# A change to a kernel

A Trainium2 kernel in raw Bass. Each change is traced through the code before it is run; then its result is given, and at the end why.

## The inputs

From the reference program:

~~~python
kernel_name = 'mk_flamingo_gated_d2_seqx_r4_5cc3b9'
~~~

The reference program's inputs, by name, type and shape:

~~~text
x: float32 [2, 1024, 256]
ctx_1024: float32 [2, 77, 256]
fside_Bx16xSxS2_0: float32 [2, 16, 1024, 77]
mask_BxS2_bf0: bool [2, 77]
g_xattn: float32 [2]
g_ffn: float32 [2]
L0_xattn_wq: float32 [256, 256]
L0_xattn_bq: float32 [256]
L0_xattn_wk: float32 [256, 256]
L0_xattn_bk: float32 [256]
L0_xattn_wv: float32 [256, 256]
L0_xattn_bv: float32 [256]
L0_xattn_wo: float32 [256, 256]
L0_xattn_bo: float32 [256]
L0_ffn_gate_w: float32 [8, 256]
L0_ffn_gate_b: float32 [8]
L0_ffn_expert_bias: float32 [8]
L0_ffn_w1: float32 [8, 256, 1024]
L0_ffn_b1: float32 [8, 1024]
L0_ffn_w2: float32 [8, 1024, 256]
L0_ffn_b2: float32 [8, 256]
L1_xattn_Wq: float32 [256, 256]
L1_xattn_bq: float32 [256]
L1_xattn_Wk: float32 [256, 256]
L1_xattn_bk: float32 [256]
L1_xattn_Wv: float32 [256, 256]
L1_xattn_bv: float32 [256]
L1_xattn_Wo: float32 [256, 256]
L1_xattn_bo: float32 [256]
L1_ffn_w_freq_real: float32 [256, 256]
L1_ffn_w_freq_imag: float32 [256, 256]
L1_ffn_bias: float32 [256]
~~~

## The kernel

This version passes the check below. Parts that the changes do not touch are left out, as marked.

~~~python
from contextlib import ExitStack
import concourse.bass as bass
from concourse import mybir
ALU = mybir.AluOpType
ACT = mybir.ActivationFunctionType
AX_X = mybir.AxisListType.X
F32 = mybir.dt.float32
U32 = mybir.dt.uint32
I32 = mybir.dt.int32
U8 = mybir.dt.uint8
P = 128
B, S, D = 2, 1024, 256
KEYS = 77
HEADS, HD = 16, 16
NJ = S // P
NT = B * NJ
DC = D // P
QH = 4
QK = QH * KEYS
UH = 8
UK = UH * KEYS
NW = 5
TW = -(-UK // NW)
UP = NW * TW
WH = 3
HV = HD + 1
FIRST_HEAD = [min(w * TW // KEYS, UH - WH) for w in range(NW)]
NE, FF = 8, 1024
# ... lines 29 to 32 left out
LAG_POST = 9
# ... lines 34 to 45 left out
def flamingo_kernel(nc, a, out):
    with ExitStack() as ctx:
        def sb(name, shape, dt=F32):
            return ctx.enter_context(nc.sbuf_tensor(name, shape, dt))
        def sem(name):
            return ctx.enter_context(nc.semaphore(name))
# ... lines 52 to 54 left out
        wide = sb("wide", [P, B * HEADS * NJ * KEYS])
        x_sb = sb("x_sb", [P, NT, D])
        s_sb = sb("s_sb", [P, 4, UP])
# ... lines 58 to 61 left out
        on_sb = sb("on_sb", [P, B, D])
        oT_sb = sb("oT_sb", [P, B, DC, P])
        b2t_sb = sb("b2t_sb", [P, D])
        kbd = sb("kbd", [P, DC, B, QH, KEYS])
        vblk = sb("vblk", [P, B, NW, DC, WH, HV])
# ... lines 67 to 71 left out
        mx_sb = sb("mx_sb", [P, 4, 8])
        rs_sb = sb("rs_sb", [P, HEADS])
        no_key = sb("no_key", [P, NT])
        in_st, in_mv = sb("in_st", [P, B, 6]), sb("in_mv", [P, B, 2])
        in_ve, in_rs = sb("in_ve", [P, B]), sb("in_rs", [P, B])
        po_st, po_mv = sb("po_st", [P, B, 6]), sb("po_mv", [P, B, 2])
        po_ve, po_rs = sb("po_ve", [P, B]), sb("po_rs", [P, B])
        mean_all, rstd_all = sb("mean_all", [P, NT]), sb("rstd_all", [P, NT])
        logit = sb("logit", [P, NT, NE])
        power = sb("power", [P, 2])
        cols = sb("cols", [P, 8])
        tg = sb("tg", [P, 4])
        b1T = sb("b1T", [P, NE * FC])
        gwT = sb("gwT", [P, DC, NE])
        gb = sb("gb", [P, 2, NE])
        slot_u = sb("slot_u", [P, NT], U32)
        tile_e = sb("tile_e", [P, MT + 1], I32)
        last_w1 = (NE - 1) * DC * FF
        pen = w1_sb[:, last_w1:last_w1 + B * NJ * KEYS].rearrange("p (b j k) -> p b j k", b=B, j=NJ)
# ... lines 91 to 95 left out
        causal = w1_sb[:, st0 + 3072:st0 + 3072 + NJ * KEYS].rearrange("p (j k) -> p j k", j=NJ)
        padraw = w1_sb[:, st0 + 3712:st0 + 3712 + 64].bitcast(U8)[:, 0:B * KEYS].rearrange("p (b k) -> p b k", b=B)
        padrow = w1_sb[:, st0 + 3776:st0 + 3776 + B * KEYS].rearrange("p (b k) -> p b k", b=B)
        PAIR = B * HEADS * 2 * KEYS
        w2_sb = wide[:, 0:NE * FC * D]
        XN0 = NJ // 2 * PAIR - NT * D
        xn_all = wide[:, XN0:XN0 + NT * D].rearrange("p (t d) -> p t d", d=D)
        y_all = xn_all
        wk1, wv1 = mat(wide, (NE - 1) * FC * D), mat(wide, (NE - 1) * FC * D + 512)
        flat = s_sb[:, :, :].rearrange("p a c -> p (a c)")
        ptf = pt_sb[:, :, :].rearrange("p a c -> p (a c)")
        ctx_at = 4 * UP - B * D
        ctx_sb = flat[0:KEYS, ctx_at:ctx_at + B * D].rearrange("p (b d) -> p b d", b=B)
# ... lines 109 to 111 left out
        ctxT = ptf[:, 0:DC * B * CTX_COPIES * KEYS].rearrange("p (cb n) -> p cb n", cb=DC * B)
        kb_at = DC * B * CTX_COPIES * KEYS
        kb_sb = ptf[:, kb_at:kb_at + DC * B * KEYS].rearrange("p (c n) -> p c n", c=DC)
        wfr = on_sb[:, :, :]
# ... lines 116 to 122 left out
        s_pad = s_sb[:, :, UK:UP]
# ... lines 124 to 126 left out
        score_ps = ctx.enter_context(nc.psum_tensor("score_ps", [P, 2, 512], F32))
        pt_ps = ctx.enter_context(nc.psum_tensor("pt_ps", [P, 2, 512], F32))
        o_ps = ctx.enter_context(nc.psum_tensor("o_ps", [P, B, 512], F32))
        in_ps = ctx.enter_context(nc.psum_tensor("in_ps", [P, 512], F32))
        out_ps = ctx.enter_context(nc.psum_tensor("out_ps", [P, 512], F32))
# ... lines 132 to 136 left out
        x_in = [sem("x_in0"), sem("x_in1")]
        raw_in = [sem(f"raw_in{i}") for i in range(4)]
        bias_in = [sem(f"bias_in{i}") for i in range(NJ // 2)]
# ... lines 140 to 145 left out
        pads_ready, pen_made, pen_done = sem("pads_ready"), sem("pen_made"), sem("pen_done")
# ... lines 147 to 151 left out
        names = ("ctx_T ctx_ev k_done kbd_ready v_done v_ready in_st in_mv in_ve in_rs scored s_taken maxed "
                 "exp_done pt_done pt_ev pv_done rs_ready on_done oT_done oT_ev wo_done resid po_st po_mv "
                 "po_ve po_rs po_xn po_T po_ev po_done po_read xn_done xnT_done xnT_ev q_done q_ev xb_done").split()
        L = [{n: sem(f"{n}_{l}") for n in names} for l in range(2)]
        subbed, in_x, fb_done = sem("subbed"), sem("in_x"), sem("fb_done")
# ... lines 157 to 162 left out
        gathered = [sem(f"gathered{i}") for i in range(NJ)]
        y_ready, x_out = sem("y_ready"), sem("x_out")
        def wait(eng, s, value):
            if not isinstance(value, int) or value > 0:
                eng.wait_ge(s, value)
        def unit_on(j, k, back=0):
            return not isinstance(j, int) or 0 <= 4 * j + k - back < UNITS
        def tile_on(j, m):
            return not isinstance(j, int) or 0 <= m < NT
        def attention_steps(eng, body):
            for j in range(3):
                for k in range(4):
                    body(j, k)
            with eng.Fori(3, NJ - 1) as j:
                for k in range(4):
                    body(j, k)
            for step in range(4 * (NJ - 1), 2 * (NT - 1) + LAG_POST + 3):
                body(step // 4, step % 4)
        ident = cst[:, C_ID:C_ID + P]
        W = dict(q=a["L0_xattn_wq"], k=a["L0_xattn_wk"], v=a["L0_xattn_wv"], o=a["L0_xattn_wo"])
        x_v = a["x"].rearrange("b (p j) d -> p b j d", j=NJ)
        out_v = out.rearrange("b (p j) d -> p b j d", j=NJ)
        bias_v = a["fside_Bx16xSxS2_0"].rearrange("b h (p j) k -> b p h (j k)", j=NJ)
        ctx_v = a["ctx_1024"].rearrange("b k d -> k b d")
        def bcast(row):
            return row.rearrange("(o n) -> o n", o=1).to_broadcast([P, row.shape[0]])
        def bias_heads(j, b, h0, n):
            at = (j // 2) * PAIR + b * HEADS * 2 * KEYS + h0 * 2 * KEYS
            v = wide[:, bass.ds(at, n * 2 * KEYS)].rearrange("p (h i k) -> p h i k", h=n, i=2)
            return v[:, :, bass.ds(j % 2, 1), :]
        def ptT(w):
            return pt_ps[0:TW, w // 4, w % 4 * P:(w % 4 + 1) * P]
        def at_most_tiles(j, count):
            return min(count, NT) if isinstance(j, int) else count
        block = ctx.enter_context(nc.Block())
        @block.sync
        def _(sp):
# ... lines 200 to 203 left out
            def load_bias(i):
                for b in range(B):
                    at = i * PAIR + b * HEADS * 2 * KEYS
                    sp.dma_start(wide[:, at:at + HEADS * 2 * KEYS].rearrange("p (h n) -> p h n", h=HEADS),
                                 bias_v[b, :, :, 2 * i * KEYS:2 * (i + 1) * KEYS]).then_inc(bias_in[i], 16)
            load_raw(0)
            load_raw(1)
            for i in range(2):
                part = slice(0, 2) if i == 0 else slice(2, NJ)
                for b in range(B):
                    xb = x_sb[:, b * NJ:(b + 1) * NJ, :]
                    sp.dma_start(xb[:, part, :], x_v[:, b, part, :]).then_inc(x_in[i], 16)
# ... lines 216 to 222 left out
            for i in range(2, NJ // 2):
# ... lines 224 to 231 left out
            sp.dma_start(xs_dram.rearrange("(r p) d -> p r d", p=P),
                         zero_sb.unsqueeze(1).to_broadcast([P, MT, D])).then_inc(zeroed, 16)
# ... lines 234 to 236 left out
            sp.wait_ge(L[0]["k_done"], 1)
            sp.wait_ge(L[0]["v_done"], B)
# ... lines 239 to 241 left out
            for i in range(NJ // 2):
                sp.wait_ge(bias_in[i], 16 * B)
                sp.sem_inc(bias_ready, 1)
            for e in range(NE - 1):
                last_pair = ((e + 1) * FC * D - 1) // PAIR
                sp.wait_ge(L[0]["s_taken"], 8 * (last_pair + 1))
                load_w2(e, w2_in)
            sp.wait_ge(L[0]["s_taken"], UNITS)
            sp.dma_start(wk1, a["L1_xattn_Wk"].rearrange("(c p) n -> p c n", c=DC)).then_inc(l1w_in, 16)
            sp.dma_start(wv1, a["L1_xattn_Wv"].rearrange("(c p) n -> p c n", c=DC)).then_inc(l1w_in, 16)
            sp.wait_ge(L[0]["pt_done"], UNITS)
# ... lines 253 to 255 left out
            sp.wait_ge(L[0]["wo_done"], NT)
# ... lines 257 to 260 left out
            sp.wait_ge(L[0]["po_done"], NT)
# ... lines 262 to 264 left out
            sp.wait_ge(L[1]["k_done"], 1)
            sp.wait_ge(L[1]["v_done"], B)
            sp.wait_ge(scattered, 16 * NT)
            def load_xs(t):
                wait(sp, xsT_done, t)
                sp.dma_start(xs_sb, xs_dram[bass.ds(t * P, P), :]).then_inc(xs_in, 16)
# ... lines 271 to 274 left out
            with sp.Fori(2, MT) as t:
                load_xs(t)
            for i in range(NJ):
                sp.wait_ge(gathered[i], 16 * B)
                sp.sem_inc(y_ready, B)
            with sp.Fori(0, NJ) as j:
                for b in range(B):
                    sp.wait_ge(L[1]["po_read"], 2 * j + b + 1)
                    sp.dma_start(out_v[:, b, bass.ds(j, 1), :], x_sb[:, bass.ds(b * NJ + j, 1), :]).then_inc(x_out, 16)
            sp.wait_ge(x_out, 16 * NT)
        @block.tensor
        def _(pe):
            def prepare(l):
                s = L[l]
                wk, wv = (wkT, wvT) if l == 0 else (wk1, wv1)
                pe.wait_ge(ctx_in if l == 0 else ctx1_in, 16)
                for c in range(DC):
                    for b in range(B):
                        at = (c * B + b) * KEYS
                        t = nc.tensor.transpose(score_ps[:, 1, at:at + KEYS], ctx_sb[:, b, c * P:(c + 1) * P],
                                                ident[0:KEYS, 0:KEYS])
# ... lines 296 to 301 left out
                for oc in range(DC):
                    for ic in range(DC):
                        t = nc.tensor.matmul(score_ps[:, 0, oc * B * KEYS:(oc + 1) * B * KEYS],
                                             wk[:, ic, oc * P:(oc + 1) * P], ctxT[:, ic * B:(ic + 1) * B, 0:KEYS],
# ... lines 306 to 324 left out
            def attend(l):
                s = L[l]
                def transpose_x(m, b):
                    pe.wait_ge(s["xn_done"], m + 1)
                    wait(pe, s["q_ev"], m)
# ... lines 330 to 346 left out
                if l == 0:
                    pe.wait_ge(s["kbd_ready"], QH)
                def step(j, k):
                    if unit_on(j, k):
# ... lines 351 to 353 left out
                        wait(pe, s["s_taken"], 4 * j + k)
# ... lines 355 to 359 left out
                        t.then_inc(s["scored"], 1)
                    if k % 2 == 0:
                        m, b = 2 * j + k // 2 - 3, (k // 2 + 1) % 2
                        if tile_on(j, m):
                            pe.wait_ge(s["on_done"], m + 1)
                            wait(pe, s["resid"], m)
# ... lines 366 to 370 left out
                            t.then_inc(s["oT_done"], 1)
# ... lines 372 to 374 left out
                    if unit_on(j, k, LAG_T):
                        k2 = (k - LAG_T) % 4
                        pe.wait_ge(s["exp_done"], 4 * j + k - LAG_T + 1)
                        wait(pe, s["pt_ev"], 4 * j + k - LAG_T)
                        for w in range(NW):
                            t = nc.tensor.transpose(ptT(w), s_sb[:, k2, w * TW:(w + 1) * TW], ident)
                        t.then_inc(s["pt_done"], 1)
                    if k % 2 == 0:
                        m = 2 * j + (k - LAG_POST - 1) // 2
                        if tile_on(j, m):
# ... lines 385 to 391 left out
                            t.then_inc(s["po_done"], 1)
                        m = 2 * j + k // 2 - 3
                        if tile_on(j, m):
# ... lines 395 to 399 left out
                            t.then_inc(s["wo_done"], 1)
                    if unit_on(j, k, LAG_V):
# ... lines 402 to 405 left out
                        if c == 0:
                            wait(pe, s["on_done"], 2 * j + (k - LAG_V) // 2 - 1)
# ... lines 408 to 415 left out
                        t.then_inc(s["pv_done"], 1)
                    if k % 2 == 1:
                        m = 2 * j + (k - LAG_POST) // 2
                        if tile_on(j, m):
                            pe.wait_ge(s["po_xn"], m + 1)
                            wait(pe, s["po_read"], m)
                            pe.wait_ge(s["resid"], at_most_tiles(j, m + 2))
# ... lines 423 to 479 left out
            pe.wait_ge(L[1]["kbd_ready"], QH)
            pe.wait_ge(L[1]["v_ready"], B * DC)
            def turn_xs(t):
                pe.wait_ge(xs_in, 16 * (t + 1))
                wait(pe, xsT_ev, t)
# ... lines 485 to 489 left out
            def hidden(t, e):
                pe.wait_ge(xsT_ev, t + 1)
                wait(pe, h_ev_a, t)
                wait(pe, h_ev_v, t)
# ... lines 494 to 499 left out
            def turn_h(t):
                pe.wait_ge(h_ev_a, t + 1)
                pe.wait_ge(h_ev_v, t + 1)
                wait(pe, hT_ev_a, t)
                wait(pe, hT_ev_v, t)
# ... lines 505 to 508 left out
            def outputs(t, e):
                pe.wait_ge(hT_ev_a, t + 1)
                pe.wait_ge(hT_ev_v, t + 1)
                wait(pe, y_ev, t)
# ... lines 513 to 535 left out
        def _(act):
            def copy(out_, in_, s):
                nc.scalar.activation(out_, in_, ACT.Copy).then_inc(s, 1)
            def attend(l):
                s = L[l]
                def keep_xT(m):
                    act.wait_ge(s["xnT_done"], m + 1)
                    wait(act, s["q_done"], m)
                    copy(xnT_sb[:, :, :].rearrange("p c t -> p (c t)"), in_ps[:, 0:D], s["xnT_ev"])
                def keep_q(m, b):
                    act.wait_ge(s["q_done"], m + 1)
                    wait(act, s["scored"], 2 * m - 2)
# ... lines 548 to 552 left out
                def step(j, k):
                    if k % 2 == 0:
# ... lines 555 to 558 left out
                        if tile_on(j, m):
                            act.wait_ge(s["oT_done"], m + 1)
                            copy(oT_sb[:, b, :, :].rearrange("p c t -> p (c t)"), out_ps[:, 0:D], s["oT_ev"])
                    else:
                        m = 2 * j + (k - 1) // 2 + 1
                        if tile_on(j, m):
                            keep_q(m, ((k - 1) // 2 + 1) % 2)
                    if unit_on(j, k, 1):
                        kk = (k - 1) % 4
                        act.wait_ge(subbed if l == 0 else s["s_taken"], 4 * j + k)
                        nc.scalar.activation(s_sb[:, kk, 0:UK], s_sb[:, kk, 0:UK], ACT.Exp).then_inc(s["exp_done"], 1)
                    if unit_on(j, k, 2):
                        act.wait_ge(s["pt_done"], 4 * j + k - 1)
                        wait(act, s["pv_done"], 4 * j + k - 3)
                        copy(pt_sb[0:TW, k % 2, :], pt_ps[0:TW, :, :].rearrange("p a n -> p (a n)")[:, 0:NW * P],
                             s["pt_ev"])
                    if k % 2 == 1:
                        m = 2 * j + (k - LAG_POST) // 2
                        if tile_on(j, m):
                            act.wait_ge(s["po_T"], m + 1)
                            wait(act, s["po_done"], m)
                            copy(po_xT.rearrange("p c t -> p (c t)"), out_ps[:, 0:D], s["po_ev"])
                attention_steps(act, step)
# ... lines 582 to 585 left out
            act.dma_start(causal, a["c_all"][:, C_CAUSAL:C_ALL].rearrange("p (j k) -> p j k", j=NJ)).then_inc(pad_in, 16)
# ... lines 587 to 589 left out
            act.dma_start(tg[:, 0:4:2], bcast(a["g_xattn"]), allow_slow_non_contiguous=True).then_inc(row_in, 16)
            act.dma_start(tg[:, 1:4:2], bcast(a["g_ffn"]), allow_slow_non_contiguous=True).then_inc(row_in, 16)
            for i, n in enumerate(("L0_xattn_bo", "L1_xattn_bo", "L1_ffn_bias")):
                act.dma_start(rows[:, i + 1, :], bcast(a[n])).then_inc(row_in, 16)
            for i in range(2):
                n = ("L0_ffn_gate_b", "L0_ffn_expert_bias")[i]
                act.dma_start(gb[:, i, :], bcast(a[n])).then_inc(gb_in, 16)
# ... lines 597 to 599 left out
            def keep_weights(first, last):
                for i in range(first, last):
                    act.wait_ge(wT_done, i + 1)
                    dst = (wkT, wq_sb[:, :, :], wvT, wo_sb[:, :, :])[i]
                    copy(dst.rearrange("p c n -> p (c n)"), (in_ps if i % 2 == 0 else out_ps)[:, :], wT_ev)
            def keep_context(l):
                s = L[l]
                act.wait_ge(s["ctx_T"], 1)
                for r in range(CTX_COPIES):
                    i = nc.scalar.activation(ctxT[:, :, r * KEYS:(r + 1) * KEYS],
                                             score_ps[:, 1, 0:DC * B * KEYS].rearrange("p (c k) -> p c k", c=DC * B),
# ... lines 611 to 616 left out
            nc.scalar.activation(tg[:, :], tg[:, :], ACT.Tanh).then_inc(tg_ready, 1)
            act.wait_ge(sm_done, 1)
            copy(gwT[:, :, :].rearrange("p c e -> p (c e)"), o_ps[:, 0, 0:DC * NE], sm_ev)
            copy(b1T[:, :], o_ps[:, 0, DC * NE:DC * NE + NE * FC], sm_ev)
# ... lines 621 to 623 left out
            copy(arT.rearrange("p b n -> p (b n)"), score_ps[:, 0, :], ar_ev)
            copy(aiT.rearrange("p b n -> p (b n)"), score_ps[:, 1, :], ar_ev)
# ... lines 626 to 629 left out
            def keep_xs(t):
                act.wait_ge(xsT_done, t + 1)
                wait(act, h_done, t)
                copy(xsT_sb[:, :, :].rearrange("p c t -> p (c t)"), in_ps[:, 0:D], xsT_ev)
            def keep_h(t):
                act.wait_ge(h_done, t + 1)
                wait(act, hT_done, t)
                copy(h_sb[:, 0:512], score_ps[:, 0, :], h_ev_a)
            def relu_h(t):
                e = act.value_load(tile_e[0:1, bass.ds(t, 1)], min_val=0, max_val=NE - 1)
                act.wait_ge(hT_done, t + 1)
                wait(act, y_done, t)
                for f in range(4):
                    i = nc.scalar.activation(hT_sb[:, f, :], pt_ps[:, 0, f * P:(f + 1) * P], ACT.Relu,
                                             bias=b1T[:, bass.ds(e * FC + f, 1)])
                i.then_inc(hT_ev_a, 1)
            act.wait_ge(slots, 2)
            act.wait_ge(L[1]["kbd_ready"], QH)
            act.wait_ge(L[1]["v_ready"], B * DC)
# ... lines 649 to 655 left out
            with act.Fori(1, MT - 2) as t:
# ... lines 657 to 664 left out
        def _(pool):
            def scatter(t):
                pool.wait_ge(xna_done, t + 1)
                nc.gpsimd.indirect_dma_start(out=xs_dram, out_offset=bass.IndirectOffsetOnAxis(slot_u[:, t:t + 1], 0),
                                             in_=xn_all[:, t, :], in_offset=None).then_inc(scattered, 16)
            def gather(m):
                t = m % B * NJ + m // B
                nc.gpsimd.indirect_dma_start(out=y_all[:, t, :], out_offset=None, in_=ys_dram,
                                             in_offset=bass.IndirectOffsetOnAxis(slot_u[:, t:t + 1], 0)
                                             ).then_inc(gathered[m // B], 16)
            def make_rstd(s, m, b, mv_, ve, rs, done, name):
                pool.wait_ge(s[name + "_mv"], m + 1)
                wait(pool, s[done], m - 1)
                nc.gpsimd.tensor_tensor(ve[:, b:b + 1], mv_[:, b, 1:2], power[:, 1:2], ALU.add).then_inc(s[name + "_ve"], 1)
                pool.wait_ge(s[name + "_ve"], m + 1)
                nc.gpsimd.tensor_tensor(rs[:, b:b + 1], ve[:, b:b + 1], power[:, 0:1], ALU.pow).then_inc(s[name + "_rs"], 1)
            def rstd_in(s, m, b):
                make_rstd(s, m, b, in_mv, in_ve, in_rs, "xn_done", "in")
            nc.gpsimd.memset(power[:, 0:1], -0.5)
            nc.gpsimd.memset(power[:, 1:2], EPS).then_inc(power_ready, 1)
            nc.gpsimd.memset(zero_sb, 0.0).then_inc(zero_ready, 1)
            pool.wait_ge(pad_in, 16 * 2)
            nc.gpsimd.tensor_copy(padrow, padraw).then_inc(pads_read, 1)
            pool.wait_ge(pads_read, 1)
            for b in range(B):
                i = nc.gpsimd.tensor_tensor(pen[:, b, :, :], causal,
# ... lines 691 to 698 stand in the diff
                v = bias_heads(j, b, c * UH, UH)[:, :, 0, :]
                nc.gpsimd.tensor_tensor(v, v, pen[:, b, bass.ds(j, 1), :].to_broadcast([P, UH, KEYS]),
                                        ALU.add).then_inc(pen_done, 1)
            def attend(l):
                s = L[l]
                def add_bo(j, b, m):
                    pool.wait_ge(s["xn_done"], m + 1)
                    xt = x_sb[:, bass.ds(b * NJ + j, 1), :]
                    nc.gpsimd.tensor_tensor(xt, xt, rows[:, 1 + l:2 + l, :], ALU.add).then_inc(s["xb_done"], 1)
                pool.wait_ge(rows_ready, 3)
                add_bo(0, 0, 0)
                add_bo(0, 1, 1)
                def step(j, k):
                    if l == 1 and isinstance(j, int):
# ... lines 713 to 723 stand in the diff
                            if l == 0:
                                jm = j + (k - 7) // 4
                                pool.wait_ge(s["po_rs"], m + 1)
                                nc.gpsimd.tensor_copy(mean_all[:, bass.ds(b * NJ + jm, 1)], po_mv[:, b, 0:1])
                                nc.gpsimd.tensor_copy(rstd_all[:, bass.ds(b * NJ + jm, 1)],
                                                      po_rs[:, b:b + 1]).then_inc(kept, 1)
                    if l == 0 and unit_on(j, k):
                        pool.wait_ge(s["maxed"], 4 * j + k + 1)
# ... lines 732 to 737 stand in the diff
                            add_bo(j + 1, b, m)
                        m, b = 2 * j + (k - LAG_POST) // 2, (k - LAG_POST) // 2 % 2
                        if l == 1 and tile_on(j, m):
                            pool.wait_ge(s["po_xn"], m + 1)
                            xt = x_sb[:, bass.ds(b * NJ + j + (k - LAG_POST) // 4, 1), :]
                            nc.gpsimd.tensor_tensor(xt, xt, rows[:, 3:4, :], ALU.add).then_inc(fb_done, 1)
                    if l == 0 and tile_on(j, 2 * j + k // 2 + 2):
                        penalize(j + 1, k // 2, k % 2)
                if l == 0:
                    pool.wait_ge(pen_made, 1)
# ... lines 748 to 750 left out
                    pool.wait_ge(L[0]["ctx_T"], 1)
# ... lines 752 to 754 left out
                attention_steps(pool, step)
# ... lines 756 to 758 left out
            for t in range(NT):
                scatter(t)
            def store_y(t):
                pool.wait_ge(y_ev, t + 1)
                pool.dma_start(ys_dram[bass.ds(t * P, P), :], y_sb).then_inc(y_out, 16)
            def load_b2(t):
                e = pool.value_load(tile_e[0:1, bass.ds(t, 1)], min_val=0, max_val=NE - 1)
                pool.dma_start(b2t_sb[:, :], a["L0_ffn_b2"][bass.ds(e, 1), :].to_broadcast([P, D])).then_inc(b2_in, 16)
            pool.wait_ge(L[0]["po_done"], NT)
            load_b2(0)
            with pool.Fori(0, MT - 1) as t:
                store_y(t)
                load_b2(t + 1)
            store_y(MT - 1)
# ... lines 773 to 780 stand in the diff
            steps = [0]
            def link(i):
# ... lines 783 to 801 stand in the diff
                wait(dve, s["xnT_done"], m - 1)
                nc.vector.tensor_scalar(xn_sb[:, b:b + 1, :], x_sb[:, bass.ds(b * NJ + j, 1), :],
                                        in_mv[:, b, 0:1], in_rs[:, b:b + 1],
                                        ALU.subtract, ALU.mult).then_inc(s["xn_done"], 1)
            def prepare(l):
                s = L[l]
                dve.wait_ge(s["k_done"], 1)
                if l == 0:
                    dve.wait_ge(cst_in, 16)
                    dve.wait_ge(col_in, 16 * 2)
                else:
                    dve.wait_ge(col1_in, 16 * 2)
                for c in range(DC):
                    i = nc.vector.tensor_scalar(kb_sb[:, c, :], score_ps[:, 0, c * B * KEYS:(c + 1) * B * KEYS],
                                                cols[:, 4 * l + 2 + c:4 * l + 3 + c], HD ** -0.5, ALU.add, ALU.mult)
                link(i)
                for h in range(QH):
                    nc.vector.tensor_scalar(kbd[:, :, :, h, :].rearrange("p c b k -> p (c b) k"),
                                            kb_sb.rearrange("p c (b k) -> p (c b) k", b=B),
                                            cst[:, C_KM + h:C_KM + h + 1], None, ALU.mult).then_inc(s["kbd_ready"], 1)
            def prepare_values(l):
                s = L[l]
                vmask = cst[0:TW, C_VM:C_VM + NW * WH].rearrange("p (w h) -> p w h", w=NW)
                for b in range(B):
                    dve.wait_ge(s["v_done"], b + 1)
                    for c in range(DC):
                        if l == 0 and c == 0:
                            nc.vector.tensor_copy(vblk[0:TW, b, :, :, :, HD],
                                                  vmask.unsqueeze(2).to_broadcast([TW, NW, DC, WH])
                                                  ).then_inc(s["v_ready"], 1)
                        pv = pt_ps[0:TW, b, 0:NW * DC * WH * HD].rearrange("p (w c h d) -> p w c h d", w=NW, c=DC, h=WH)
                        nc.vector.tensor_tensor(vblk[0:TW, b, :, c, :, 0:HD], pv[:, :, c, :, :],
# ... lines 834 to 844 stand in the diff
                                    ALU.min).then_inc(flags_read, 1)
            dve.wait_ge(flags_read, 1)
            nc.vector.tensor_scalar(pen.rearrange("p b j k -> p (b j k)"), pen.rearrange("p b j k -> p (b j k)"),
                                    MASKED, None, ALU.mult).then_inc(pen_made, 1)
            link(nc.vector.tensor_scalar(no_key[:, :], no_key[:, :], 3e38, 10.0, ALU.mult, ALU.mult))
            link(nc.vector.tensor_scalar(no_key[:, :], no_key[:, :], 0.0, None, ALU.mult))
            dve.wait_ge(tg_ready, 1)
            for i, g in ((1, 0), (2, 2), (3, 3)):
                nc.vector.tensor_scalar(rows[:, i, :], rows[:, i, :], tg[:, g:g + 1], None, ALU.mult
                                        ).then_inc(rows_ready, 1)
            prepare_values(0)
            dve.wait_ge(x_in[1], 16 * B)
            dve.wait_ge(gb_in, 16 * 2)
# ... lines 858 to 953 stand in the diff
                                wait(dve, kept, m)
                            if l == 0 and isinstance(j, int) and m == 0:
                                dve.wait_ge(zeroed, 16)
                            nc.vector.tensor_scalar(po_x.unsqueeze(1), x_sb[:, bass.ds(t, 1), :],
                                                    po_mv[:, b, 0:1], po_rs[:, b:b + 1],
                                                    ALU.subtract, ALU.mult).then_inc(s["po_xn"], 1)
                attention_steps(dve, step)
            attend(0)
            def te(i):
                return rt[:, i, :].rearrange("p (t e) -> p t e", e=NE)
            def et(i):
                return rt[:, i, :].rearrange("p (e t) -> p e t", e=NE)
            def c8(at):
                return cst[:, at:at + NE].unsqueeze(1).to_broadcast([P, NT, NE])
            dve.wait_ge(L[0]["po_read"], NT)
            dve.wait_ge(pen_done, UNITS)
            link(nc.vector.tensor_tensor(te(0), logit[:, :, :], gb[:, 1, :].unsqueeze(1).to_broadcast([P, NT, NE]),
                                         ALU.add))
            top = rt[:, 3, 0:NT]
            link(nc.vector.tensor_reduce(top, te(0), AX_X, ALU.max))
            link(nc.vector.tensor_tensor(te(1), te(0), top.unsqueeze(2).to_broadcast([P, NT, NE]), ALU.is_equal))
            link(nc.vector.tensor_tensor(te(1), te(1), c8(C_RANK), ALU.mult))
            link(nc.vector.tensor_tensor(te(1), te(1), c8(C_LAST), ALU.max))
            link(nc.vector.tensor_reduce(top, te(1), AX_X, ALU.max))
            nc.vector.tensor_tensor(te(2), te(1), top.unsqueeze(2).to_broadcast([P, NT, NE]),
                                    ALU.is_equal).then_inc(hot, 1)
            dve.wait_ge(ranked, 1)
            link(nc.vector.tensor_copy(et(4), o_ps[:, 1, P:2 * P].rearrange("p (t e) -> p e t", e=NE)))
            link(nc.vector.tensor_tensor_scan(rt[:, 5, :], cst[:, C_RESET:C_RESET + P], rt[:, 4, :], 0.0,
                                              ALU.mult, ALU.add))
            link(nc.vector.tensor_tensor(et(6), et(5)[:, :, NT - 1:NT].to_broadcast([P, NE, NT]),
                                         cst[:, C_THR:C_THR + NT].unsqueeze(1).to_broadcast([P, NE, NT]),
                                         ALU.is_gt))
            n_tiles, ends, start = rt[:, 7, 0:NE], rt[:, 7, 16:16 + NE], rt[:, 7, 32:32 + NE]
            link(nc.vector.tensor_reduce(n_tiles, et(6), AX_X, ALU.add))
            link(nc.vector.tensor_tensor_scan(ends, cst[:, C_ONE:C_ONE + NE], n_tiles, 0.0, ALU.mult, ALU.add))
            link(nc.vector.tensor_tensor(start, ends, n_tiles, ALU.subtract))
            link(nc.vector.tensor_scalar(start, start, float(P), None, ALU.mult))
            link(nc.vector.tensor_tensor(rt[:, 5, :], rt[:, 5, :], rt[:, 4, :], ALU.subtract))
            link(nc.vector.tensor_tensor(et(5), et(5), start.unsqueeze(2).to_broadcast([P, NE, NT]), ALU.add))
            link(nc.vector.tensor_tensor(te(8), o_ps[:, 1, 0:P].rearrange("p (t e) -> p t e", e=NE),
                                         rt[:, 5, :].rearrange("p (e t) -> p t e", e=NE), ALU.add))
            link(nc.vector.tensor_tensor(te(8), te(8), te(2), ALU.mult))
            link(nc.vector.tensor_reduce(top, te(8), AX_X, ALU.add))
            link(nc.vector.tensor_copy(slot_u[:, :], top))
            cmp_ = rt[:, 9:11, :].rearrange("p i n -> p (i n)")[:, 0:MT * (NE - 1)].rearrange("p (t e) -> p t e", t=MT)
            link(nc.vector.tensor_tensor(cmp_, cst[:, C_TILE:C_TILE + MT].unsqueeze(2).to_broadcast([P, MT, NE - 1]),
                                         ends[:, 0:NE - 1].unsqueeze(1).to_broadcast([P, MT, NE - 1]), ALU.is_ge))
            link(nc.vector.tensor_reduce(rt[:, 11, 0:MT], cmp_, AX_X, ALU.add))
            nc.vector.tensor_copy(tile_e[:, 0:MT], rt[:, 11, 0:MT]).then_inc(slots, 2)
            dve.wait_ge(kept, NT)
            for t in range(NT):
                nc.vector.tensor_scalar(xn_all[:, t, :], x_sb[:, t, :], mean_all[:, t:t + 1], rstd_all[:, t:t + 1],
                                        ALU.subtract, ALU.mult).then_inc(xna_done, 1)
            prepare(1)
            prepare_values(1)
            def keep_h(t):
                dve.wait_ge(h_done, t + 1)
                wait(dve, hT_done, t)
                nc.vector.tensor_copy(h_sb[:, 512:1024], score_ps[:, 1, :]).then_inc(h_ev_v, 1)
            def relu_h(t):
                e = dve.value_load(tile_e[0:1, bass.ds(t, 1)], min_val=0, max_val=NE - 1)
                dve.wait_ge(hT_done, t + 1)
                wait(dve, y_done, t)
                for f in range(4, FC):
                    i = nc.vector.tensor_scalar(hT_sb[:, f, :], pt_ps[:, 1, (f - 4) * P:(f - 3) * P],
                                                b1T[:, bass.ds(e * FC + f, 1)], 0.0, ALU.add, ALU.max)
                i.then_inc(hT_ev_v, 1)
            def keep_y(t):
                dve.wait_ge(y_done, t + 1)
                dve.wait_ge(b2_in, 16 * (t + 1))
                wait(dve, y_out, 16 * t)
                nc.vector.tensor_tensor(y_sb, o_ps[:, 0, 0:D], b2t_sb[:, :], ALU.add).then_inc(y_ev, 1)
            dve.wait_ge(dft_in, 16 * 5)
            dve.wait_ge(m_done, 1)
            dve.wait_ge(L[1]["ctx_T"], 1)
            keep_h(0)
            relu_h(0)
            keep_h(1)
            keep_y(0)
            with dve.Fori(1, MT - 2) as t:
                relu_h(t)
                keep_h(t + 1)
                keep_y(t)
            relu_h(MT - 2)
            keep_h(MT - 1)
# ... lines 1040 to 1050 stand in the diff
        'L0_xattn_wo', 'L0_xattn_bo', 'L0_ffn_gate_w', 'L0_ffn_gate_b', 'L0_ffn_expert_bias',
        'L0_ffn_w1', 'L0_ffn_b1', 'L0_ffn_w2', 'L0_ffn_b2',
        'L1_xattn_Wq', 'L1_xattn_bq', 'L1_xattn_Wk', 'L1_xattn_bk', 'L1_xattn_Wv', 'L1_xattn_bv',
        'L1_xattn_Wo', 'L1_xattn_bo', 'L1_ffn_w_freq_real', 'L1_ffn_w_freq_imag', 'L1_ffn_bias']
def _constants():
    import numpy as np
    c = np.zeros((P, C_ALL), np.float32)
    p = np.arange(P)
    c[:, C_ID:C_ID + P] = np.eye(P)
    c[:, C_TRI:C_TRI + P] = p[:, None] < p[None, :]
    c[:, C_ONE:C_ONE + P] = 1.0
    c[:, C_KM:C_KM + QH] = (p[:, None] % 64) // HD == np.arange(QH)
    for w in range(NW):
        head = (w * TW + p[:TW, None]) // KEYS
# ... lines 1065 to 1067 left out
    c[:, C_RESET:C_RESET + P] = p % NT != 0
    c[:, C_THR:C_THR + NT] = P * np.arange(NT)
    c[:, C_TILE:C_TILE + MT] = np.arange(MT)
    query = p[:, None, None] * NJ + np.arange(NJ)[None, :, None]
    c[:, C_CAUSAL:C_ALL] = np.where(np.arange(KEYS)[None, None, :] > query, 1.0, 0.0).reshape(P, -1)
# ... lines 1073 to 1091 left out
~~~

## The check

Each version is built for the chip and then run in the instruction-level simulator with its race detector on. The run must end, and the outputs must be finite and agree with the reference within bounds. A version can fail by a data race, a semaphore race, a deadlock, NaN or inf, wrong values, a read of memory that it has not written, or a refusal by the build. The simulator fills memory that was never written with NaN and refuses most reads of bytes that still belong to an earlier tile.

## Change 1, to the kernel above

~~~diff
--- before.py
+++ after.py
@@ -691,8 +691,8 @@
                                             padrow[:, b, :].unsqueeze(1).to_broadcast([P, NJ, KEYS]), ALU.add)
             i.then_inc(flags_made, 1)
             pool.wait_ge(power_ready, 1)
-            rstd_in(L[0], 0, 0)
-            rstd_in(L[0], 1, 1)
+            for m in range(3):
+                rstd_in(L[0], m, m % B)
             def penalize(j, b, c):
                 if c == 0:
                     pool.wait_ge(bias_ready, j // 2 + 1)
@@ -713,11 +713,7 @@
                         for m in range(GATHERED_FIRST + 3 * (4 * j + k) // 2, GATHERED_FIRST + 3 * (4 * j + k + 1) // 2):
                             if m < NT:
                                 gather(m)
-                    if k % 2 == 0:
-                        m = 2 * j + k // 2 + 2
-                        if tile_on(j, m):
-                            rstd_in(s, m, k // 2)
-                    else:
+                    if k % 2 == 1:
                         m, b = 2 * j + (k - 7) // 2, (k - 7) // 2 % 2
                         if tile_on(j, m):
                             make_rstd(s, m, b, po_mv, po_ve, po_rs, "po_xn", "po")
@@ -732,6 +728,10 @@
                         v = s_sb[:, k, 0:UK].rearrange("p (h k) -> p h k", h=UH)
                         nc.gpsimd.tensor_tensor(v, v, mx_sb[:, k, :].unsqueeze(2).to_broadcast([P, UH, KEYS]),
                                                 ALU.subtract).then_inc(subbed, 1)
+                    if k % 2 == 0:
+                        m = 2 * j + k // 2 + 3
+                        if tile_on(j, m):
+                            rstd_in(s, m, (k // 2 + 1) % 2)
                     if k % 2 == 1:
                         m, b = 2 * j + (k - 1) // 2 + 2, k // 2
                         if tile_on(j, m):
@@ -773,8 +773,8 @@
             pool.wait_ge(y_out, 16 * MT)
             for m in range(GATHERED_FIRST):
                 gather(m)
-            rstd_in(L[1], 0, 0)
-            rstd_in(L[1], 1, 1)
+            for m in range(3):
+                rstd_in(L[1], m, m % B)
             attend(1)
         @block.vector
         def _(dve):
@@ -783,19 +783,27 @@
                 steps[0] += 1
                 i.then_inc(dve_step, 1)
                 dve.wait_ge(dve_step, steps[0])
-            def stats_in(l, j, b, m):
-                s = L[l]
+            def add_y(j, b, m):
                 xt = x_sb[:, bass.ds(b * NJ + j, 1), :]
-                if l == 1:
-                    dve.wait_ge(y_ready, m + 1)
-                    nc.vector.scalar_tensor_tensor(out=xt, in0=y_all[:, bass.ds(b * NJ + j, 1), :], scalar=tg[:, 1:2],
-                                                   in1=xt, op0=ALU.mult, op1=ALU.add).then_inc(in_x, 1)
-                    dve.wait_ge(x_in[1], 16 * B)
-                    dve.wait_ge(in_x, m + 1)
-                nc.vector.bn_stats(in_st[:, b, :], xt).then_inc(s["in_st"], 1)
+                dve.wait_ge(y_ready, m + 1)
+                nc.vector.scalar_tensor_tensor(out=xt, in0=y_all[:, bass.ds(b * NJ + j, 1), :], scalar=tg[:, 1:2],
+                                               in1=xt, op0=ALU.mult, op1=ALU.add).then_inc(in_x, 1)
+                dve.wait_ge(in_x, m + 1)
+            def stats_in(s, j, b, m):
+                nc.vector.bn_stats(in_st[:, b, :], x_sb[:, bass.ds(b * NJ + j, 1), :]).then_inc(s["in_st"], 1)
                 dve.wait_ge(s["in_st"], m + 1)
             def aggregate_in(s, b):
                 nc.vector.bn_aggr(in_mv[:, b, :], in_st[:, b, :]).then_inc(s["in_mv"], 1)
+            def first_stats(l):
+                for m in range(3):
+                    if l == 1:
+                        add_y(m // B, m % B, m)
+                    stats_in(L[l], m // B, m % B, m)
+                    if m == 2:
+                        norm_x(l, 0, 0, 0)
+                        dve.wait_ge(L[l]["xn_done"], 1)
+                    aggregate_in(L[l], m % B)
+                norm_x(l, 0, 1, 1)
             def norm_x(l, j, b, m):
                 s = L[l]
                 dve.wait_ge(s["in_rs"], m + 1)
@@ -834,11 +842,7 @@
                                                 vmask.unsqueeze(3).to_broadcast([TW, NW, WH, HD]),
                                                 ALU.mult).then_inc(s["v_ready"], 1)
             dve.wait_ge(x_in[0], 16 * B)
-            for b in range(B):
-                stats_in(0, 0, b, b)
-                aggregate_in(L[0], b)
-            norm_x(0, 0, 0, 0)
-            norm_x(0, 0, 1, 1)
+            first_stats(0)
             prepare(0)
             dve.wait_ge(flags_made, 1)
             nc.vector.tensor_reduce(no_key[:, :], pen.rearrange("p b j k -> p (b j) k"), AX_X,
@@ -858,96 +862,100 @@
             def attend(l):
                 s = L[l]
                 dve.wait_ge(pads_ready, l + 1)
+                def leave(j, k):
+                    m, b = 2 * j + (k - 7) // 2, (k - 7) // 2 % 2
+                    if tile_on(j, m):
+                        xt = x_sb[:, bass.ds(b * NJ + j + (k - 7) // 4, 1), :]
+                        dve.wait_ge(s["wo_done"], m + 1)
+                        dve.wait_ge(s["xb_done"], m + 1)
+                        nc.vector.scalar_tensor_tensor(
+                            out=xt, in0=out_ps[:, 0:D].unsqueeze(1), scalar=tg[:, 2 * l:2 * l + 1], in1=xt,
+                            op0=ALU.mult, op1=ALU.add).then_inc(s["resid"], 1)
+                    m, b = 2 * j + (k - 11) // 2, (k - 11) // 2 % 2
+                    if tile_on(j, m):
+                        t = b * NJ + j + (k - 11) // 4
+                        dve.wait_ge(s["po_done"], m + 1)
+                        if l == 0:
+                            nc.vector.tensor_tensor(logit[:, bass.ds(t, 1), :], out_ps[:, D:D + NE].unsqueeze(1),
+                                                    gb[:, 0:1, :], ALU.add).then_inc(s["po_read"], 1)
+                        else:
+                            xt = x_sb[:, bass.ds(t, 1), :]
+                            dve.wait_ge(fb_done, m + 1)
+                            nc.vector.scalar_tensor_tensor(
+                                out=xt, in0=out_ps[:, D:2 * D].unsqueeze(1), scalar=tg[:, 3:4], in1=xt,
+                                op0=ALU.mult, op1=ALU.add).then_inc(s["po_read"], 1)
+                    m, b = 2 * j + (k - 1) // 2 - 2, (k - 1) // 2
+                    if tile_on(j, m):
+                        ov = o_ps[:, b, 0:HEADS * HV].rearrange("p (h e) -> p h e", e=HV)
+                        dve.wait_ge(s["pv_done"], 2 * m + 2)
+                        nc.vector.reciprocal(rs_sb[:, :], ov[:, :, HD]).then_inc(s["rs_ready"], 1)
+                        dve.wait_ge(s["rs_ready"], m + 1)
+                        wait(dve, s["oT_done"], m - 1)
+                        onv = on_sb[:, b, :].rearrange("p (h d) -> p h d", d=HD)
+                        rsv = rs_sb[:, :].unsqueeze(2).to_broadcast([P, HEADS, HD])
+                        if l == 0:
+                            nc.vector.scalar_tensor_tensor(
+                                out=onv, in0=ov[:, :, 0:HD], scalar=no_key[:, bass.ds(b * NJ + j - 1, 1)],
+                                in1=rsv, op0=ALU.add, op1=ALU.mult).then_inc(s["on_done"], 1)
+                        else:
+                            nc.vector.tensor_tensor(onv, ov[:, :, 0:HD], rsv, ALU.mult).then_inc(s["on_done"], 1)
+                def softmax(j, k, part):
+                    c, b = k % 2, k // 2
+                    sv = s_sb[:, k, 0:UK].rearrange("p (q h k) -> p q h k", q=2, h=QH)
+                    pv = score_ps[:, :, 0:QK].rearrange("p q (h k) -> p q h k", h=QH)
+                    mq = mx_sb[:, k, :].rearrange("p (q h) -> p q h", q=2)
+                    if part == 0:
+                        dve.wait_ge(s["scored"], 4 * j + k + 1)
+                    if part == 0 and l == 0:
+                        wait(dve, s["pt_done"], 4 * j + k - 3)
+                        dve.wait_ge(pen_done, 4 * j + k + 1)
+                        nc.vector.tensor_tensor(
+                            sv, pv, bias_heads(j, b, UH * c, UH).rearrange("p (q h) i k -> p q h (i k)", q=2),
+                            ALU.add).then_inc(s["s_taken"], 1)
+                    elif part == 0:
+                        nc.vector.tensor_reduce(mq, pv, AX_X, ALU.max).then_inc(s["maxed"], 1)
+                    elif l == 0:
+                        dve.wait_ge(s["s_taken"], 4 * j + k + 1)
+                        wait(dve, subbed, 4 * j + k - 3)
+                        nc.vector.tensor_reduce(mx_sb[:, k, :], s_sb[:, k, 0:UK].rearrange("p (h k) -> p h k", h=UH),
+                                                AX_X, ALU.max).then_inc(s["maxed"], 1)
+                    else:
+                        dve.wait_ge(s["maxed"], 4 * j + k + 1)
+                        wait(dve, s["pt_done"], 4 * j + k - 3)
+                        nc.vector.tensor_tensor(
+                            sv, pv, mq.unsqueeze(3).to_broadcast([P, 2, QH, KEYS]), ALU.subtract
+                        ).then_inc(s["s_taken"], 1)
                 def step(j, k):
+                    ahead, ahead_b = 2 * j + k // 2 + 3, (k // 2 + 1) % 2
+                    ahead_j = j + 1 + (k // 2 + 1) // 2
+                    after, after_b = 2 * j + (k - 7) // 2, (k - 7) // 2 % 2
+                    if k % 2 == 0 and l == 1 and tile_on(j, ahead):
+                        add_y(ahead_j, ahead_b, ahead)
+                    if k % 2 == 1:
+                        leave(j, k)
+                        if tile_on(j, after):
+                            dve.wait_ge(s["resid"], after + 1)
+                    if unit_on(j, k):
+                        softmax(j, k, 0)
+                    if k % 2 == 0 and tile_on(j, ahead):
+                        stats_in(s, ahead_j, ahead_b, ahead)
+                    if k % 2 == 1 and tile_on(j, after):
+                        nc.vector.bn_stats(po_st[:, after_b, :], x_sb[:, bass.ds(after_b * NJ + j + (k - 7) // 4, 1), :]
+                                           ).then_inc(s["po_st"], 1)
+                        dve.wait_ge(s["po_st"], after + 1)
+                    if unit_on(j, k):
+                        softmax(j, k, 1)
+                    if k % 2 == 0 and tile_on(j, ahead):
+                        aggregate_in(s, ahead_b)
+                    if k % 2 == 1 and tile_on(j, after):
+                        nc.vector.bn_aggr(po_mv[:, after_b, :], po_st[:, after_b, :]).then_inc(s["po_mv"], 1)
                     if k % 2 == 0:
                         m = 2 * j + k // 2 + 2
                         if tile_on(j, m):
-                            stats_in(l, j + 1, k // 2, m)
-                    else:
-                        m, b = 2 * j + (k - 1) // 2 - 2, (k - 1) // 2
-                        if tile_on(j, m):
-                            ov = o_ps[:, b, 0:HEADS * HV].rearrange("p (h e) -> p h e", e=HV)
-                            dve.wait_ge(s["pv_done"], 2 * m + 2)
-                            nc.vector.reciprocal(rs_sb[:, :], ov[:, :, HD]).then_inc(s["rs_ready"], 1)
-                            dve.wait_ge(s["rs_ready"], m + 1)
-                            wait(dve, s["oT_done"], m - 1)
-                            onv = on_sb[:, b, :].rearrange("p (h d) -> p h d", d=HD)
-                            rsv = rs_sb[:, :].unsqueeze(2).to_broadcast([P, HEADS, HD])
-                            if l == 0:
-                                nc.vector.scalar_tensor_tensor(
-                                    out=onv, in0=ov[:, :, 0:HD], scalar=no_key[:, bass.ds(b * NJ + j - 1, 1)],
-                                    in1=rsv, op0=ALU.add, op1=ALU.mult).then_inc(s["on_done"], 1)
-                            else:
-                                nc.vector.tensor_tensor(onv, ov[:, :, 0:HD], rsv, ALU.mult).then_inc(s["on_done"], 1)
-                        m, b = 2 * j + (k - 7) // 2, (k - 7) // 2 % 2
-                        if tile_on(j, m):
-                            t = b * NJ + j + (k - 7) // 4
-                            xt = x_sb[:, bass.ds(t, 1), :]
-                            dve.wait_ge(s["wo_done"], m + 1)
-                            dve.wait_ge(s["xb_done"], m + 1)
-                            nc.vector.scalar_tensor_tensor(
-                                out=xt, in0=out_ps[:, 0:D].unsqueeze(1), scalar=tg[:, 2 * l:2 * l + 1], in1=xt,
-                                op0=ALU.mult, op1=ALU.add).then_inc(s["resid"], 1)
-                        m, b = 2 * j + (k - 11) // 2, (k - 11) // 2 % 2
-                        if tile_on(j, m):
-                            t = b * NJ + j + (k - 11) // 4
-                            dve.wait_ge(s["po_done"], m + 1)
-                            if l == 0:
-                                nc.vector.tensor_tensor(logit[:, bass.ds(t, 1), :], out_ps[:, D:D + NE].unsqueeze(1),
-                                                        gb[:, 0:1, :], ALU.add).then_inc(s["po_read"], 1)
-                            else:
-                                xt = x_sb[:, bass.ds(t, 1), :]
-                                dve.wait_ge(fb_done, m + 1)
-                                nc.vector.scalar_tensor_tensor(
-                                    out=xt, in0=out_ps[:, D:2 * D].unsqueeze(1), scalar=tg[:, 3:4], in1=xt,
-                                    op0=ALU.mult, op1=ALU.add).then_inc(s["po_read"], 1)
-                        m, b = 2 * j + (k - 7) // 2, (k - 7) // 2 % 2
-                        if tile_on(j, m):
-                            xt = x_sb[:, bass.ds(b * NJ + j + (k - 7) // 4, 1), :]
-                            dve.wait_ge(x_in[1], 16 * B)
-                            dve.wait_ge(s["resid"], m + 1)
-                            nc.vector.bn_stats(po_st[:, b, :], xt).then_inc(s["po_st"], 1)
-                            dve.wait_ge(s["po_st"], m + 1)
-                    def aggregate():
-                        if k % 2 == 0 and tile_on(j, 2 * j + k // 2 + 2):
-                            aggregate_in(s, k // 2)
-                        if k % 2 == 1 and tile_on(j, 2 * j + (k - 7) // 2):
-                            b = (k - 7) // 2 % 2
-                            nc.vector.bn_aggr(po_mv[:, b, :], po_st[:, b, :]).then_inc(s["po_mv"], 1)
-                    if not unit_on(j, k):
-                        aggregate()
-                    else:
-                        c, b = k % 2, k // 2
-                        sv = s_sb[:, k, 0:UK].rearrange("p (q h k) -> p q h k", q=2, h=QH)
-                        pv = score_ps[:, :, 0:QK].rearrange("p q (h k) -> p q h k", h=QH)
-                        dve.wait_ge(s["scored"], 4 * j + k + 1)
-                        wait(dve, s["pt_done"], 4 * j + k - 3)
-                        if l == 0:
-                            dve.wait_ge(pen_done, 4 * j + k + 1)
-                            nc.vector.tensor_tensor(
-                                sv, pv, bias_heads(j, b, UH * c, UH).rearrange("p (q h) i k -> p q h (i k)", q=2),
-                                ALU.add).then_inc(s["s_taken"], 1)
-                            aggregate()
-                            dve.wait_ge(s["s_taken"], 4 * j + k + 1)
-                            wait(dve, subbed, 4 * j + k - 3)
-                            nc.vector.tensor_reduce(mx_sb[:, k, :], s_sb[:, k, 0:UK].rearrange("p (h k) -> p h k", h=UH),
-                                                    AX_X, ALU.max).then_inc(s["maxed"], 1)
-                        else:
-                            mq = mx_sb[:, k, :].rearrange("p (q h) -> p q h", q=2)
-                            nc.vector.tensor_reduce(mq, pv, AX_X, ALU.max).then_inc(s["maxed"], 1)
-                            aggregate()
-                            dve.wait_ge(s["maxed"], 4 * j + k + 1)
-                            nc.vector.tensor_tensor(
-                                sv, pv, mq.unsqueeze(3).to_broadcast([P, 2, QH, KEYS]), ALU.subtract
-                            ).then_inc(s["s_taken"], 1)
-                    if k % 2 == 0:
-                        m = 2 * j + k // 2 + 2
-                        if tile_on(j, m):
                             norm_x(l, j + 1, k // 2, m)
-                    else:
-                        m, b = 2 * j + (k - 7) // 2, (k - 7) // 2 % 2
-                        if tile_on(j, m):
-                            t = b * NJ + j + (k - 7) // 4
+                        m, b = 2 * j + (k - 8) // 2, (k - 8) // 2 % 2
+                        if tile_on(j, m):
+                            t = b * NJ + j + (k - 8) // 4
                             dve.wait_ge(s["po_rs"], m + 1)
                             wait(dve, s["po_T"], m)
                             if l == 0:
@@ -1040,11 +1048,7 @@
             keep_y(MT - 2)
             relu_h(MT - 1)
             keep_y(MT - 1)
-            for b in range(B):
-                stats_in(1, 0, b, b)
-                aggregate_in(L[1], b)
-            norm_x(1, 0, 0, 0)
-            norm_x(1, 0, 1, 1)
+            first_stats(1)
             attend(1)
 _INS = ['x', 'ctx_1024', 'fside_Bx16xSxS2_0', 'mask_BxS2_bf0', 'g_xattn', 'g_ffn',
         'L0_xattn_wq', 'L0_xattn_bq', 'L0_xattn_wk', 'L0_xattn_bk', 'L0_xattn_wv', 'L0_xattn_bv',
~~~

### Trace

1. Hunks, in order.
 - Pool prologue L0: `rstd_in` now runs for m = 0, 1, 2 (in_mv, in_ve, in_rs).
 - Pool step: the even-k `rstd_in` of tile `2*j + k // 2 + 2` goes from the front of the step.
 - Pool step: an even-k `rstd_in` of tile `2*j + k//2 + 3` now follows the subtract.
 - Pool prologue L1: three `rstd_in` calls.
 - DVE helpers: `stats_in` splits into `add_y` and `stats_in`. `first_stats` is new. The repeated `x_in[1]` waits go.
 - DVE prologue L0 calls `first_stats(0)`.
 - DVE `attend`: input statistics run one tile further ahead. Leaving work comes first and softmax splits in two. The post norm moves from odd k to the following even k.
 - DVE end calls `first_stats(1)`.

2. Prologue, L0. DVE does stats and aggregate for tiles 0 and 1, then stats for tile 2 (j=1, b=0). That tile lies in `part = slice(0, 2)`, covered by `dve.wait_ge(x_in[0], 16 * B)`. Does aggregate 2 overwrite in_mv slot 0 too soon? Pool reads it for tile 0 before in_rs reaches 1, `norm_x` 0 waits for in_rs 1, and `dve.wait_ge(L[l]["xn_done"], 1)` precedes the aggregate. Pool's m=2 call waits in_mv 3 and xn_done 1, and both arrive. `norm_x` 1 waits xnT_done for m-1 = 0, so it does not block. The L0 prologue closes.

3. Steady input work. Let i = 2j + k//2. DVE even step i takes stats and aggregate of tile i+3, then norms i+2. Pool even step i makes rstd of i+3, so the norm of i+2 uses the rstd made at step i-1. Does Pool overwrite in_rs early? `wait(pool, s[done], m - 1)` demands xn_done ≥ i+2, meaning norm i+1 of the same slot is complete. The cross-engine reads of in_mv by Pool end before in_rs is raised, and norm i+1 waited for that. The remaining pair, norm i+1 reading and aggregate i+3 writing in_mv, is on DVE alone: `dve.wait_ge(s["in_st"], m + 1)` in `stats_in`, which waits for a bn_stats issued after norm i+1, stands before the aggregate. No cross-engine race appears.

4. Does Pool wait against DVE? At an even step Pool waits maxed first and subtracts, then waits in_mv for i+3. DVE issues maxed, then the aggregate, without needing Pool's answer to the current unit (`wait(dve, subbed, 4 * j + k - 3)` is an older count). At an odd step Pool waits po_mv for i-3 before maxed, and DVE issues both before needing the reply. This order makes progress.

5. Post path. At odd i DVE does resid i-3 and po statistics i-3. At even i it norms i-4 after po_rs i-3. PE's odd step i takes tile i-4 with `po_xn` ≥ i-3, raised at DVE's even step i. Can the aggregate of tile a=i-3 overwrite po_mv while Pool copies the mean of a-2? The norm of a-1, in the even step before, had `wait(dve, kept, m)` with m = a-1, which covers tiles through a-2. That closes. The tail reaches tile 15 at i=19 (step 38), and the last step is 41, which covers logit tile 15 at i=20.

6. Split softmax and leave. Part 0 waits scored before either PSUM read, and L0 keeps pt_done before s_sb is written. In L1 the pt_done wait stands before the subtract, DVE's only write of s_sb in `softmax`. out_ps is read in the old order, resid then po_read, after wo_done and po_done. The old code also took these before the unit's scored wait, and the operands are unchanged.

7. Range of the extra lookahead. `tile_on` is `not isinstance(j, int) or 0 <= m < NT`; inside `eng.Fori(3, NJ - 1)` j is a runtime value, so the guard is always true. The trips are j = 3, 4, 5, 6; static steps resume at 4*7 = 28. First trip j=3, k=0: ahead 9, ahead_j 4, b 1. Middle trip j=5, k=2: ahead 14, ahead_j 7, b 0. Last trip j=6, k=0: ahead 15, ahead_j 7, b 1. Last trip j=6, k=2: ahead = 12+1+3 = 16, ahead_j = 6+1+(1+1)//2 = 8, ahead_b 0. NT is 16, so tile 16 does not exist. The old lookahead of 2 peaked at 15.

8. What does tile 16 do in L0? bn_stats reads x_sb[:, 8], the stored tile b=1, j=0: in bounds, written long before. in_st and in_mv slot 0 are written and both counts reach 17. Pool's matching `rstd_in` waits in_mv ≥ 17 and xn_done ≥ 15, both reached. Tile 14, the previous user of slot 0, was normed at i=12, and tile 15 uses slot 1. The static steps give ahead 17 and higher, which the guard refuses. L0 survives with a spare calculation.

9. What does tile 16 do in L1? `if k % 2 == 0 and l == 1 and tile_on(j, ahead): add_y(ahead_j, ahead_b, ahead)` runs `dve.wait_ge(y_ready, m + 1)`, here y_ready ≥ 17. The printed raises are `for i in range(NJ)` with `sp.sem_inc(y_ready, B)`: 8 × 2 = 16 in all. No later gather can add one, because SP then goes to the output loop. DVE halts at j=6, k=2 of L1. No resid, maxed or po_read follows from it; Pool waits in_mv, PE and ACT wait s_taken, and SP waits po_read.

10. Earlier L1 demand: `first_stats(1)` needs y_ready ≥ 3, so 4, hence tiles 0 to 3 gathered in Pool's prologue. GATHERED_FIRST is on a left-out line, so that cannot be settled. If it were too small, the result would be another stall, of the same kind.

11. Weighing: no race or bad operand is found in L0, and the buffer order holds. The wait for 17 on a semaphore that ends at 16 is met on every schedule. The forecast is that the run stops in layer 1 with DVE and everything behind it waiting for ever.

Verdict before the run: it deadlocks (chance of passing: 3 in 100).

### Result

The version deadlocked.

~~~text
DeadlockException: Deadlock detected!
simulate(): machine quiescent with 14 timeline(s) still parked — deadlock:
  The program has branches, so an instruction said to be still to come may never run.
  Core 0: DVE is stuck at I-5128 (FusedRegOps, just before kernel.py:789): y_ready (Sem253) is 16 and must be >= 17. Everything found on this core that adds to it has run; SP I-162 (EventSemaphore) is the last in program order.
  Core 0: ACT is stuck at I-2805 (Activation, kernel.py:569): s_taken_1 (Sem192) is 26 and must be >= 27. DVE I-4680 (TensorTensor, kernel.py:925) adds 1 on each pass of its loop, and DVE is stuck in that loop at I-5128; 7 more instructions would add to it.
  Core 0: PL is stuck at I-3533 (EventSemaphore, just before kernel.py:678): in_mv_1 (Sem188) is 16 and must be >= 17. DVE I-4681 (BNStatsAggregate, kernel.py:796) adds 1 on each pass of its loop, and DVE is stuck in that loop at I-5128; 1 more instruction would add to it.
  Core 0: PE is stuck at I-1887 (Matmult, kernel.py:356): s_taken_1 (Sem192) is 26 and must be >= 27. DVE I-4680 (TensorTensor, kernel.py:925) adds 1 on each pass of its loop, and DVE is stuck in that loop at I-5128; 7 more instructions would add to it.
  Core 0: SP is stuck at I-4967 (FusedRegOps, just before kernel.py:283): po_read_
~~~

## Trying a fix

Steps 7 and 9 found it. DVE is stuck at y_ready 16, must be >= 17, in add_y for tile 16, reached at j = 6, k = 2 inside Fori(3, NJ - 1). Pool's in_mv_1 >= 17 and the s_taken_1 >= 27 waits of ACT and PE follow; the SP line is cut.

~~~diff
--- before.py
+++ after.py
@@ -170,12 +170,12 @@
         def tile_on(j, m):
             return not isinstance(j, int) or 0 <= m < NT
-        def attention_steps(eng, body):
+        def attention_steps(eng, body, end=NJ - 1):
             for j in range(3):
                 for k in range(4):
                     body(j, k)
-            with eng.Fori(3, NJ - 1) as j:
+            with eng.Fori(3, end) as j:
                 for k in range(4):
                     body(j, k)
-            for step in range(4 * (NJ - 1), 2 * (NT - 1) + LAG_POST + 3):
+            for step in range(4 * end, 2 * (NT - 1) + LAG_POST + 3):
                 body(step // 4, step % 4)
         ident = cst[:, C_ID:C_ID + P]
@@ -753,5 +753,5 @@
                 pool.wait_ge(y_out, 16 * MT) if l == 1 else None
                 nc.gpsimd.memset(s_pad, 0.0).then_inc(pads_ready, 1)
-                attention_steps(pool, step)
+                attention_steps(pool, step, NJ - 2)
             attend(0)
             pool.wait_ge(slots, 2)
@@ -966,5 +966,5 @@
                                                     po_mv[:, b, 0:1], po_rs[:, b:b + 1],
                                                     ALU.subtract, ALU.mult).then_inc(s["po_xn"], 1)
-                attention_steps(dve, step)
+                attention_steps(dve, step, NJ - 2)
             attend(0)
             def te(i):
~~~

DVE and Pool now leave their loops after j = 5, where the lookahead peaks at tile 14. At static j = 6 the guard keeps tile 15 and refuses 16 in both layers, so every input count ends at 16. PE and ACT keep their loops. Integer j = 6 adds no gather, and the steps cover the same range. The remaining risk is the layer 1 tail, which the stall hid, and the longer unrolled programs. Chance of passing: 88 in 100.

The patched version passed the check.

The run confirms the cure: DVE and Pool no longer ask for tile 16, and the run ends with its outputs within bounds. It was not run on a chip. No order is added; what is given up is one runtime trip of DVE and Pool, now unrolled, and layer 0's spare tile 16. PE and ACT keep `Fori(3, NJ - 1)`, which their own lookahead did not outgrow in this run.

## Why change 1 failed

The deciding rule is in the code: `tile_on` returns true for any runtime `j`, so inside the loop only the loop's end bounds the tile number. Before the change, the lookahead of 2 peaked at 15 on the last trip, the last real tile. The loop's end protected these lines, not the guard.

A chip would hang too (not run): no printed line raises the semaphore again, and the Trainium skill's hang page lists unsatisfiable semaphore waits as a cause.

The trace in hindsight. The forecast was right, by the true cause. Step 7 decided it, and step 9 paired the wait with the total of the increments. The message confirms step 9, and reaching layer 1's last runtime trip confirms step 8's view that tile 16 is survivable in layer 0 in the simulator. Step 10 rested on the left-out `GATHERED_FIRST`; `first_stats(1)` was passed in this run, so that doubt is settled, and the patched version keeps the same prologue. The cross-engine race closures of steps 3 and 5 are supported by the patched version's check in the simulator only.

To carry over. When a software-pipelined loop is made to look further ahead and its guard acts only on integer indices, compute the largest tile on the last runtime trip and compare its waits with the total of the increments.
